# Two-layer graph network with pooled attention after an on-chip eigendecomposition

A Trainium2 kernel in raw Bass, and a series of changes to it. Each change is traced through the code, then its result is given.

The first part works on the adjacency matrix: a loop over N - 2 columns, then `ROUNDS` = 6 rounds in which DVE runs leaf sweeps interleaved with sign counting, helped by PE, ACT and Pool, to obtain the matrices the layers use. The second part pushes T = 256 items (128 graphs, two layers) through a pipeline in which step s works on items X = s, Y = s - 1 and Z = s - 2. PE writes matmul results into the PSUM banks `b_a` to `b_w` and the two-bank `b_f`; ACT and DVE evacuate them into SBUF tiles with two, four or eight slots, and Pool does part of the scaling. Engines are ordered only by semaphores: `reached` waits for item t as the value t + 1 and emits no wait when that value is not positive. In the sweeps, `q` raises `chainq` once per instruction of a group and makes DVE wait for the whole group before the next one is issued.

## The inputs

The reference program's inputs, by name, type and shape:

~~~text
x: float32 [128, 120, 512]
adj: float32 [120, 120]
L0_gnn_W1: float32 [512, 128]
L0_gnn_b1: float32 [128]
L0_gnn_W2: float32 [128, 512]
L0_gnn_b2: float32 [512]
L0_gnn_g_w: float32 [128, 120]
L0_gnn_g_b: float32 [128]
L0_gnn_th_w: float32 [128, 120]
L0_gnn_th_b: float32 [128]
L0_gnn_ph_w: float32 [128, 120]
L0_gnn_ph_b: float32 [128]
L0_gnn_wo_w: float32 [120, 128]
L0_gnn_wo_b: float32 [120]
L0_gnn_bn_gamma: float32 [120]
L0_gnn_bn_beta: float32 [120]
L0_gnn_bn_mean: float32 [120]
L0_gnn_bn_var: float32 [120]
L1_gnn_W1: float32 [512, 128]
L1_gnn_b1: float32 [128]
L1_gnn_W2: float32 [128, 512]
L1_gnn_b2: float32 [512]
L1_gnn_g_w: float32 [128, 120]
L1_gnn_g_b: float32 [128]
L1_gnn_th_w: float32 [128, 120]
L1_gnn_th_b: float32 [128]
L1_gnn_ph_w: float32 [128, 120]
L1_gnn_ph_b: float32 [128]
L1_gnn_wo_w: float32 [120, 128]
L1_gnn_wo_b: float32 [120]
L1_gnn_bn_gamma: float32 [120]
L1_gnn_bn_beta: float32 [120]
L1_gnn_bn_mean: float32 [120]
L1_gnn_bn_var: float32 [120]
~~~

## The kernel

This version passes the check below. Parts that the changes do not touch are left out, as marked.

~~~python
import numpy as np
import concourse.bass as bass
from concourse import mybir
from contextlib import ExitStack
F32 = mybir.dt.float32
I32 = mybir.dt.int32
ALU = mybir.AluOpType
ACT = mybir.ActivationFunctionType
AX = mybir.AxisListType
GRAPHS, N, DIN, HID = 128, 120, 512, 128
LN_EPS = BN_EPS = 1e-5
NC = DIN // 128
NPOOL = DIN // 2
ROWCH = DIN // 128
LEVELS = [15, 30, 60, 120]
NL = len(LEVELS)
LEAF = LEVELS[0]
LEAVES = N // LEAF
POINTS = 16
ROUNDS = 6
LANES = NL * POINTS
SWEEPS_ROUND = 5
SWEEPS = ROUNDS * SWEEPS_ROUND
MORE = 2 * LEAF
EPS = 2.0 ** -24
# ... lines 26 to 50 left out
def build(nc, ins, out):
    T = 2 * GRAPHS
    BODY = 16
    LEAD = 4
    TURNS = (T - LEAD) // BODY
    TABLES = {n: a.shape for n, a in shape_constants().items()}
    with ExitStack() as ctx:
        def sb(name, *shape):
            return ctx.enter_context(nc.sbuf_tensor("sb_" + name, list(shape), F32))
        def psum(name, cols):
            return ctx.enter_context(nc.psum_tensor("ps_" + name, [128, cols], F32))
        def sem(name):
            return ctx.enter_context(nc.semaphore("s_" + name))
        tab = {n: sb("tab_" + n, *s) for n, s in TABLES.items()}
        ident = tab["ident"]
        def levels(t, inner=N):
            return t[0:N, :].rearrange("p (a b) -> p a b", b=inner)
        adj = sb("adj", N, N)
        IAQ = sb("IAQ", N, 3 * N)
# ... lines 70 to 79 left out
        SEGH = LEAF + 2
# ... lines 81 to 86 left out
        NF = 2 * NL
# ... lines 88 to 92 left out
        NJ = NL - 1
# ... lines 94 to 115 left out
        undone, undone_int = sb("undone", B, 1), ctx.enter_context(nc.sbuf_tensor("sb_undone_int", [B, 1], I32))
        root, unit, de = sb("root", B, 1), sb("unit", B, 1), sb("de", B, 2, 2)
        cs2, csr, csf = sb("cs2", B, 2, n15), sb("csr", B, 2, n15), sb("csf", B, SWEEPS_ROUND, 3, n15)
        vleaf, vleafg, ovl, ov, ovs = (sb("vleaf", N, n15), sb("vleafg", N, n15 * LEAVES), sb("ovl", N, n15 * n15),
                                       sb("ov", N, n15), sb("ovs", N, n15))
        U, UTI = sb("U", N, N), sb("UTI", N, N)
        w = []
        for L in range(2):
            w.append(dict(W1=sb(f"W1_{L}", 128, NC, HID), W2=sb(f"W2_{L}", HID, DIN),
                          gT=sb(f"gT_{L}", N + 1, HID), pT=sb(f"pT_{L}", N + 1, HID), th=sb(f"th_{L}", HID, N + 1),
                          woT=sb(f"woT_{L}", HID, N), b1=sb(f"b1_{L}", HID, 1), b2=sb(f"b2_{L}", N, DIN),
                          shift=sb(f"shift_{L}", N, 1), ushift=sb(f"ushift_{L}", N, 1), g=sb(f"g_{L}", HID, N), p=sb(f"p_{L}", HID, N),
                          wo=sb(f"wo_{L}", N, HID), col=sb(f"col_{L}", N, 8)))
        SLOTS = 8
        xs = sb("xs", N, SLOTS, DIN)
        h, aggT, h1, x2 = sb("h", N, 2, DIN), sb("aggT", 128, 2, NC * N), sb("h1", HID, 2, N), sb("x2", 128, 4, DIN)
        phi, gp = sb("phi", HID, 2, NPOOL), sb("gp", HID, 2, NPOOL)
        key, val = sb("key", N + 1, 2, NPOOL), sb("val", 128, 2, 2 * N)
        prob, probT = sb("prob", 128, 2, ROWCH, NPOOL), sb("probT", 128, 2, 2, DIN)
        nmax, rsum, rinv = sb("nmax", 128, 2, ROWCH), sb("rsum", 128, 2, ROWCH), sb("rinv", 128, 2, ROWCH)
        bst, mv, ln, expo = sb("bst", N, 2, 6), sb("mv", N, 2, 2), sb("ln", N, 2, 4), sb("expo", 128, 1)
        lneps = sb("lneps", N, 1)
        b_a, b_h, b_c, b_e, b_u, b_w = (psum(n, 512) for n in "ahceuw")
        b_f = psum("f", 1024)
        p_bc, p_row, p_up, p_t, p_o = b_a, b_h, b_c, b_e, b_u
        names = """loaded wloaded chain chainP chainq chainm sturm points xd signs signprod counted cntread
            ones deg adjT dinvdiag dinvrow matrix colsq norm2 norm headA headA_sb xA headQ headQ_sb xQ qrow yrow outerA outerQ Qready
            diagin diagrow vecs vecsT bars barsrow vecsT_sb overlap passin passout final finalT finalT_sb spectrum basis nsq nrt
            leafq1 leafr1 leafq2 leafr2 leafq3 leafr3 leafcs leafz leafend leafflag leafmore leafspread rotchain lnchain bnchain
            bnscale woscaled wT wready
            stats lnr h agg aggT h1p h1 x2p x2 phip phi gpp gp keyp key valp val f nmax exp rinv pna pnb pt pta ptb out x"""
        S = {n: sem(n) for n in names.split()}
        s_in = [sem(f"in{i}") for i in range(SLOTS)]
        s_out = [sem(f"out{i}") for i in range(SLOTS)]
        LOADS = len(TABLES) + 1
        WLOADS = 2 * 16
        block = ctx.enter_context(nc.Block())
        BESIDE = [[0], [1, 2], [3], [4, 5], [6, 7]]
        def layer(t):
            return (t % 8) // 4
        def slot(t):
            return ((t % 16) // 8) * 4 + t % 4
        def on(base, t):
            return not isinstance(base, int) or 0 <= t < T
        def reached(eng, s, base, t):
            v = base + t + 1
            if not isinstance(v, int) or v > 0:
                eng.wait_ge(S[s], v)
        def run_items(eng, step):
            for s in range(LEAD):
                step(0, s)
            with eng.Fori(0, TURNS * BODY, BODY) as base:
                for s in range(LEAD, LEAD + BODY):
                    step(base, s)
            for s in range(LEAD + TURNS * BODY, T + 2):
                step(0, s)
        @block.sync
        def _(sp):
            for name in TABLES:
                sp.dma_start(tab[name][:, :], ins["tab_" + name]).then_inc(S["loaded"], 16)
            sp.dma_start(adj[:, :], ins["adj"]).then_inc(S["loaded"], 16)
            col = lambda ap: ap.rearrange("(p a) -> p a", a=1)
            row = lambda ap: ap.rearrange("(a p) -> a p", a=1)
            for L in range(2):
                W, g = w[L], (lambda k: ins[f"L{L}_gnn_{k}"])
                for dst, src in (
# ... lines 182 to 196 left out
                        (W["col"][:, 4:5], col(g("bn_var")))):
                    sp.dma_start(dst, src).then_inc(S["wloaded"], 16)
            for b in range(SLOTS):
                sp.dma_start(xs[:, b, :], ins["x"][b]).then_inc(s_in[b], 16)
            def graph(ap, i):
                return ap[i] if isinstance(i, int) else ap[bass.ds(i, 1)].rearrange("a n d -> (a n) d")
            def store(G, b):
                sp.wait_ge(S["x"], 16 * G + (b // 4) * 8 + 4 + b % 4 + 1)
                sp.dma_start(graph(out, SLOTS * G + b), xs[:, b, :]).then_inc(s_out[b], 16)
            def reload(G, b):
                sp.wait_ge(s_out[b], 16 * G + 16)
                sp.dma_start(xs[:, b, :], graph(ins["x"], SLOTS * G + SLOTS + b)).then_inc(s_in[b], 16)
            EIGHTS = GRAPHS // SLOTS
# ... lines 210 to 220 left out
        def _(pe):
            mm, transpose = nc.tensor.matmul, nc.tensor.transpose
            pe.wait_ge(S["loaded"], 16 * LOADS)
            pe.wait_ge(S["ones"], 1)
            mm(p_bc[0:N, 0:1], adj[:, :], ones[0:N, 0:1], start=True, stop=True).then_inc(S["deg"], 1)
# ... lines 226 to 229 left out
            with pe.Fori(0, N - 2, 2) as even:
                for k in (even, even + 1):
# ... lines 232 to 241 left out
                    pe.wait_ge(S["yrow"], k + 1)
                    mm(b_f[0:N, 0:N], tv[:, :], vwy[:, 2 * N:3 * N], start=True, stop=True).then_inc(S["outerQ"], 1)
            pe.wait_ge(S["diagin"], 1)
            mm(p_bc[0:N, 0:3 * N], ones[0:N, 0:N], diag6[:, 0:3 * N], start=True, stop=True).then_inc(S["diagrow"], 1)
            pe.sem_inc(S["counted"], 1)
            with pe.Fori(0, ROUNDS * LEAVES, LEAVES) as base:
                for seg in range(LEAVES):
                    pe.wait_ge(S["signprod"], base + seg + 2)
                    if seg == 0:
                        pe.wait_ge(S["cntread"], base + 1)
                    for j in range(LEAF):
                        last = mm(b_w[0:N, seg * LANES:(seg + 1) * LANES], ident[0:N, 0:N], chg[:, j * LANES:(j + 1) * LANES],
                                  start=(j == 0), stop=(j == LEAF - 1))
                    last.then_inc(S["counted"], 1)
            pe.wait_ge(S["leafflag"], 1)
            mm(p_t[0:B, 0:1], ones[0:B, 0:B], undone[:, :], start=True, stop=True).then_inc(S["leafflag"], 1)
# ... lines 258 to 280 left out
            pe.wait_ge(S["basis"], 1)
            pe.wait_ge(S["wloaded"], 16 * WLOADS)
            for L in range(2):
                pe.wait_ge(S["woscaled"], L + 1)
# ... lines 285 to 291 left out
            def step(base, s):
                X, Y, Z = s, s - 1, s - 2
# ... lines 294 to 300 left out
                if on(base, Z):
                    reached(pe, "x", base, Z - 1)
                    mm(b_u[0:N, :], UTI[:, :], x2[0:N, Z % 4, :], start=True, stop=False)
                if on(base, X):
                    reached(pe, "aggT", base, X)
                    reached(pe, "key", base, X - 2)
                    for c in range(NC):
                        last = mm(b_h[0:HID, 0:N], w[layer(X)]["W1"][:, c, :], aggT[:, X % 2, c * N:(c + 1) * N],
                                  start=(c == 0), stop=(c == NC - 1))
                    last.then_inc(S["h1p"], 1)
                if on(base, Y):
                    reached(pe, "x2", base, Y)
                    if on(base, X):
                        reached(pe, "aggT", base, X)
                    mm(b_a[0:HID, :], w[layer(Y)]["pT"][:, :], x2[0:N + 1, Y % 4, :], start=True,
                       stop=True).then_inc(S["phip"], 1)
                if on(base, X):
                    reached(pe, "h1", base, X)
                    mm(b_c[0:N, :], h1[:, X % 2, :], w[layer(X)]["W2"][:, :], start=True, stop=True).then_inc(S["x2p"], 1)
                if on(base, Y):
                    reached(pe, "gp", base, Y - 1)
                    mm(b_e[0:HID, :], w[layer(Y)]["gT"][:, :], x2[0:N + 1, Y % 4, :], start=True,
                       stop=True).then_inc(S["gpp"], 1)
                if on(base, Z):
                    for half, s_norm in enumerate(("pna", "pnb")):
                        reached(pe, s_norm, base, Z)
                        for c in range(ROWCH):
                            last = transpose(b_f[:, half * 512 + c * 128:half * 512 + (c + 1) * 128],
                                             prob[:, Z % 2, c, half * 128:(half + 1) * 128], ident[:, :])
                        last.then_inc(S["pt"], 1)
                if on(base, Y):
                    reached(pe, "phi", base, Y)
                    if on(base, X):
                        reached(pe, "h1", base, X)
                    mm(b_h[0:N + 1, 0:NPOOL], w[layer(Y)]["th"][:, :], phi[:, Y % 2, :], start=True,
                       stop=True).then_inc(S["keyp"], 1)
                if on(base, Z):
                    reached(pe, "pta", base, Z)
                    reached(pe, "val", base, Z)
                    mm(b_u[0:N, :], val[:, Z % 2, 0:N], probT[:, Z % 2, 0, :], start=False, stop=False)
                if on(base, Y):
                    reached(pe, "gp", base, Y)
                    reached(pe, "val", base, Y - 1)
                    for c in range(2):
                        last = mm(b_w[:, c * N:(c + 1) * N], gp[:, Y % 2, c * 128:(c + 1) * 128], w[layer(Y)]["woT"][:, :],
                                  start=True, stop=True)
                    last.then_inc(S["valp"], 1)
                if on(base, Z):
                    reached(pe, "ptb", base, Z)
                    mm(b_u[0:N, :], val[:, Z % 2, N:2 * N], probT[:, Z % 2, 1, :], start=False,
                       stop=True).then_inc(S["out"], 1)
                if on(base, Y):
                    reached(pe, "key", base, Y)
                    if on(base, Z):
                        reached(pe, "pta", base, Z)
                        reached(pe, "ptb", base, Z)
                    for c in range(ROWCH):
                        last = mm(b_f[:, c * NPOOL:(c + 1) * NPOOL], x2[0:N + 1, Y % 4, c * 128:(c + 1) * 128],
                                  key[:, Y % 2, :], start=True, stop=True)
                    last.then_inc(S["f"], 1)
            run_items(pe, step)
        @block.scalar
        def _(act):
            A = nc.scalar.activation
            act.wait_ge(S["matrix"], 1)
            with act.Fori(0, N - 2, 2) as even:
                for k in (even, even + 1):
                    act.wait_ge(S["norm2"], k + 1)
                    A(scr[0:1, 0:1], p_bc[0:1, 0:1], ACT.Sqrt, bias=scr[0:1, 15:16]).then_inc(S["norm"], 1)
                    act.wait_ge(S["headA"], k + 1)
                    A(hrows[:, 0:N], p_row[0:1, 0:N], ACT.Copy).then_inc(S["headA_sb"], 1)
# ... lines 372 to 375 left out
            def cosines(k):
                act.wait_ge(S["leafq3"], k + 1)
                A(csr[:, :, :], cs2[:, :, :], ACT.Sqrt).then_inc(S["leafr3"], 1)
            def roots(k):
                act.wait_ge(S["leafq1"], k + 1)
                A(root[:, :], qc[:, 4:5], ACT.Sqrt, scale=0.25, bias=picked[:, 1:2]).then_inc(S["leafr1"], 1)
                act.wait_ge(S["leafq2"], k + 1)
                A(unit[:, :], qc[:, 32:33], ACT.Sqrt).then_inc(S["leafr2"], 1)
            with act.Fori(0, ROUNDS) as r:
                for i, segs in enumerate(BESIDE):
                    cosines(SWEEPS_ROUND * r + i)
                    roots(SWEEPS_ROUND * r + i)
                    for seg in segs:
                        act.wait_ge(S["sturm"], LEAVES * r + seg + 1)
                        act.wait_ge(S["signprod"], LEAVES * r + seg + 1)
                        A(sgn_b[:, :], hist[:, seg % 2, 1:, :].rearrange("p a b -> p (a b)"), ACT.Sign).then_inc(S["signs"], 1)
            cosines(SWEEPS)
            act.wait_ge(S["nsq"], 1)
# ... lines 394 to 396 left out
            with act.If(some > 0):
                act.sem_inc(S["leafr1"], 1)
                act.sem_inc(S["leafr2"], 1)
                with act.Fori(0, MORE) as j:
                    cosines(j + (SWEEPS + 1))
                    roots(j + (SWEEPS + 1))
                cosines(SWEEPS + 1 + MORE)
            act.wait_ge(S["wloaded"], 16 * WLOADS)
            def relu_h(base, t):
                reached(act, "lnr", base, t)
                reached(act, "agg", base, t - 2)
                A(h[:, t % 2, :], xs[:, slot(t), :], ACT.Relu, bias=ln[:, t % 2, 2:3],
                  scale=ln[:, t % 2, 1:2]).then_inc(S["h"], 1)
            relu_h(0, 0)
            def step(base, s):
                X, Y, Z = s, s - 1, s - 2
                if on(base, X):
                    reached(act, "agg", base, X)
                    reached(act, "h1p", base, X - 2)
                    A(aggT[:, X % 2, :], b_a[:, 0:NC * N], ACT.Copy).then_inc(S["aggT"], 1)
                def hidden():
                    reached(act, "h1p", base, X)
                    reached(act, "x2p", base, X - 2)
                    A(h1[:, X % 2, :], b_h[0:HID, 0:N], ACT.Relu, bias=w[layer(X)]["b1"][:, :]).then_inc(S["h1"], 1)
                if on(base, Z):
                    reached(act, "nmax", base, Z)
                    for c in range(ROWCH):
                        last = A(prob[:, Z % 2, c, :], b_f[:, c * NPOOL:(c + 1) * NPOOL], ACT.Exp,
                                 bias=nmax[:, Z % 2, c:c + 1], accum_out=rsum[:, Z % 2, c:c + 1])
                        if c == ROWCH - 2 and on(base, X):
                            hidden()
                    last.then_inc(S["exp"], 1)
                elif on(base, X):
                    hidden()
                if on(base, Z):
                    act.wait_ge(S["pt"], 2 * (base + Z) + 1)
                    reached(act, "out", base, Z - 2)
                    A(probT[:, Z % 2, 0, :], b_f[:, 0:512], ACT.Copy).then_inc(S["pta"], 1)
                if on(base, s + 1):
                    relu_h(base, s + 1)
                if on(base, Y):
                    reached(act, "keyp", base, Y)
                    reached(act, "f", base, Y - 2)
                    A(key[:, Y % 2, :], b_h[0:N + 1, 0:NPOOL], ACT.Copy).then_inc(S["key"], 1)
                    reached(act, "valp", base, Y)
                    reached(act, "out", base, Y - 2)
                    A(val[:, Y % 2, :], b_w[:, 0:2 * N], ACT.Copy).then_inc(S["val"], 1)
            run_items(act, step)
        @block.gpsimd
        def _(pool):
            P = nc.gpsimd
            n = [0]
            def then(ins):
                n[0] += 1
                ins.then_inc(S["chainP"], 1)
                pool.wait_ge(S["chainP"], n[0])
            then(P.memset(expo[:, :], -0.5))
            then(P.memset(lneps[:, :], LN_EPS))
            pool.wait_ge(S["deg"], 2)
            then(P.tensor_tensor(scr[:, 5:6], scr[:, 3:4], expo[0:N, :], ALU.pow))
            pool.sem_inc(S["deg"], 1)
            pool.wait_ge(S["wloaded"], 16 * WLOADS)
            for L in range(2):
                col = w[L]["col"]
# ... lines 461 to 483 left out
            def points_less_diagonal(seg):
                xd4 = xd[:, seg % 2].rearrange("p k (a b) -> p k a b", b=POINTS)
                P.tensor_tensor(xd4, x3.unsqueeze(1).to_broadcast([N, LEAF, NL, POINTS]),
                                D4[:, :, seg * LEAF:(seg + 1) * LEAF].rearrange("p l k -> p k l").unsqueeze(3).to_broadcast([N, LEAF, NL, POINTS]),
                                ALU.subtract).then_inc(S["xd"], 1)
            with pool.Fori(0, ROUNDS) as r:
                pool.wait_ge(S["points"], r + 1)
                points_less_diagonal(1)
                for i, segs in enumerate(BESIDE):
                    if segs is not BESIDE[-1]:
                        rotate(SWEEPS_ROUND * r + i, i)
                    for seg in segs:
                        k = LEAVES * r + seg
                        pool.wait_ge(S["signs"], k + 3)
                        pool.wait_ge(S["counted"], k + 1)
                        P.tensor_tensor(chg[:, :], sgn_b[:, LANES:], sgn_b[:, :LEAF * LANES], ALU.mult).then_inc(S["signprod"], 1)
                        if seg + 2 < LEAVES:
                            points_less_diagonal(seg + 2)
# ... lines 502 to 509 left out
            def ln_scale(base, t):
                pool.sem_clear(S["lnchain"])
                reached(pool, "stats", base, t)
                reached(pool, "h", base, t - 2)
                q = t % 2
                P.tensor_tensor(ln[:, q, 0:1], mv[:, q, 1:2], lneps[:, :], ALU.add).then_inc(S["lnchain"], 1)
                pool.wait_ge(S["lnchain"], 1)
                P.tensor_tensor(ln[:, q, 1:2], ln[:, q, 0:1], expo[0:N, :], ALU.pow).then_inc(S["lnchain"], 1)
                pool.wait_ge(S["lnchain"], 2)
                P.tensor_tensor(ln[:, q, 3:4], mv[:, q, 0:1], ln[:, q, 1:2], ALU.mult).then_inc(S["lnchain"], 1)
                pool.wait_ge(S["lnchain"], 3)
                P.tensor_scalar(ln[:, q, 2:3], ln[:, q, 3:4], -1.0, None, ALU.mult).then_inc(S["lnr"], 1)
            ln_scale(0, 0)
            def step(base, s):
                Z = s - 2
                if on(base, Z):
                    reached(pool, "rinv", base, Z)
                    P.tensor_tensor(prob[:, Z % 2, :, 0:128], prob[:, Z % 2, :, 0:128],
                                    rinv[:, Z % 2, :].unsqueeze(2).to_broadcast([128, ROWCH, 128]),
                                    ALU.mult).then_inc(S["pna"], 1)
                if on(base, s + 1):
                    ln_scale(base, s + 1)
            run_items(pool, step)
        @block.vector
        def _(dve):
            V = nc.vector
            TT, TS, STT, reduce, copy = V.tensor_tensor, V.tensor_scalar, V.scalar_tensor_tensor, V.tensor_reduce, V.tensor_copy
            n = [0]
            def then(*group):
                for i in group:
                    i.then_inc(S["chain"], 1)
                n[0] += len(group)
                dve.wait_ge(S["chain"], n[0])
            def fresh_chain():
                dve.sem_clear(S["chain"])
                n[0] = 0
            idN = ident[0:N, 0:N]
            V.memset(ones[:, :], 1.0).then_inc(S["ones"], 1)
            then(V.memset(scr[:, 15:16], 1e-30))
            dve.wait_ge(S["loaded"], 16 * LOADS)
            then(reduce(scr[:, 1:2], adj[:, :], AX.X, ALU.add), TT(tA[:, :], adj[:, :], idN, ALU.mult))
            then(reduce(scr[:, 2:3], tA[:, :], AX.X, ALU.add))
# ... lines 552 to 567 left out
            R = lambda j: scr[0:1, j:j + 1]
            def column_below(k):
                column, mask, head = Amat[:, bass.ds(k, 1)], tab["below"][:, bass.ds(k, 1)], ident[0:N, bass.ds(k + 1, 1)]
                then(STT(colsq[:, 0:1], column, mask, column, ALU.mult, ALU.mult),
                     TT(colsq[:, 1:2], column, head, ALU.mult), TT(xcol[:, :], column, mask, ALU.mult), copy(hcol[:, :], head))
                dve.sem_inc(S["colsq"], 1)
# ... lines 574 to 612 left out
            def all4(t):
                return t[:, :].unsqueeze(1).to_broadcast([N, NL, N])
# ... lines 615 to 630 left out
            C = lambda j: qc[:, j:j + 1]
# ... lines 632 to 649 left out
            LAST = n15 - 1
            Dscl, Es = DE[:, 0, 0:n15], DE[:, 1, :]
            E2s, mL, mL1 = Es[:, 1:n15 + 1], two2[:, 1:n15 + 1], two2[:, 0:n15]
            def where(out, mask, data):
                return V.copy_predicated(out, mask.bitcast(I32), data)
            def wide(c):
                return c.to_broadcast([B, n15])
            nq, nm = [0], [0]
            def q(*group):
                for i in group:
                    i.then_inc(S["chainq"], 1)
                nq[0] += len(group)
                yield
                dve.wait_ge(S["chainq"], nq[0])
            def m(*group):
                for i in group:
                    i.then_inc(S["chainm"], 1)
                nm[0] += len(group)
                yield
                dve.wait_ge(S["chainm"], nm[0])
            def rotations(k, b=0):
                dve.wait_ge(S["leafr3"], k + 1)
                dve.wait_ge(S["leafz"], k + 1)
                return [TT(x15[:, :], csr[:, 0, :], scos[:, :], ALU.mult), TT(csf[:, b, 1, :], csr[:, 1, :], ssin[:, :], ALU.mult),
                        STT(csf[:, b, 2, :], csr[:, 1, :], -1.0, ssin[:, :], ALU.mult, ALU.mult)]
            def sweep(k, b=0):
                yield from q(TT(t15[:, 0:LAST], d[:, 0:LAST], d[:, 1:n15], ALU.mult))
                yield from q(STT(kb[:, 0:LAST], t15[:, 0:LAST], -1.0, t15[:, 0:LAST], ALU.mult, ALU.max))
                yield from q(STT(small[:, 0:LAST], kb[:, 0:LAST], EPS * EPS, e2[:, 0:LAST], ALU.mult, ALU.is_ge),
                             STT(nots[:, 0:LAST], kb[:, 0:LAST], EPS * EPS, e2[:, 0:LAST], ALU.mult, ALU.is_lt))
                yield from q(TT(ka[:, :], nots[:, :], pos[:, :], ALU.mult), TT(kb[:, :], small[:, :], pos[:, :], ALU.mult))
                yield from q(reduce(lo_i[:, :], ka[:, :], AX.X, ALU.min), *rotations(k, b))
                yield from q(STT(ka[:, :], pos[:, :], lo_i[:, :], kb[:, :], ALU.is_gt, ALU.mult),
                             STT(pick[:, 0:3, :], pos[:, :].unsqueeze(1).to_broadcast([B, 3, n15]), lo_i[:, :], W3[:, :, :],
# ... lines 684 to 687 left out
                dve.sem_inc(S["leafcs"], 1)
                yield from q(reduce(picked[:, :], pick[:, :, :], AX.X, ALU.add), reduce(hi_i[:, :], ka[:, :], AX.X, ALU.min))
                d_l, e2_l, se_l, d_l1 = [picked[:, j:j + 1] for j in range(4)]
                yield from q(TT(C(0), d_l1, d_l, ALU.subtract), TT(C(2), d_l1, d_l, ALU.add), TS(dd[:, :], d, d_l, None, ALU.subtract),
                             TS(lt_h[:, :], pos[:, :], hi_i[:, :], None, ALU.is_lt), TS(at_h[:, :], pos[:, :], hi_i[:, :], None, ALU.is_equal),
                             TS(gt_h[:, :], pos[:, :], hi_i[:, :], None, ALU.is_gt), TT(two[:, :], hi_i[:, :], lo1[:, :], ALU.is_equal))
                yield from q(TT(C(4), C(0), C(0), ALU.mult), TT(dd[:, :], dd[:, :], dd[:, :], ALU.mult), TS(C(1), C(0), 0.5, None, ALU.mult),
                             TS(C(5), C(0), 0.0, -0.5, ALU.is_ge, ALU.add), TT(win[:, :], ge_l[:, :], lt_h[:, :], ALU.mult))
                dve.sem_inc(S["leafq1"], 1)
                yield from q(TS(C(5), C(5), 2.0, None, ALU.mult), TT(dd[:, :], dd[:, :], e2, ALU.add), TT(inwin[:, :], win[:, :], at_h[:, :], ALU.max),
                             TT(e2w[:, :], e2, win[:, :], ALU.mult))
                yield from q(STT(C(6), C(5), 1e-30, C(1), ALU.mult, ALU.add), TT(dd[:, :], dd[:, :], inwin[:, :], ALU.mult))
                yield from q(reduce(C(31), dd[:, :], AX.X, ALU.max), TS(C(30), two[:, :], -1.0, 1.0, ALU.mult, ALU.add))
                dve.wait_ge(S["leafr1"], k + 1)
                yield from q(TS(C(6), root[:, :], C(5), C(6), ALU.mult, ALU.add), TS(C(31), C(31), 0.5, 1e-30, ALU.mult, ALU.max))
                yield from q(V.reciprocal(C(7), C(6)), V.reciprocal(C(32), C(31)))
                dve.sem_inc(S["leafq2"], 1)
                yield from q(TS(C(9), C(7), e2_l, d_l, ALU.mult, ALU.subtract), TS(E2s, e2w[:, :], C(32), None, ALU.mult), copy(Dscl[:, :], gt_h[:, :]),
                             copy(dprev[:, 1:n15], d[:, 0:LAST]), TT(C(10), C(6), C(6), ALU.mult))
                dve.wait_ge(S["leafr2"], k + 1)
                yield from q(TS(nd[:, :], d, C(9), unit[:, :], ALU.add, ALU.mult), TS(C(8), C(9), -1.0, None, ALU.mult),
                             TT(C(33), C(31), unit[:, :], ALU.mult), TS(inwin2[:, :], inwin[:, :], C(30), None, ALU.mult), copy(dbase[:, :], d))
                yield from q(where(Dscl[:, :], inwin[:, :], nd[:, :]), where(dprev[:, :], at_l[:, :], wide(C(8))),
                             TS(maskA[:, :], inwin2[:, :], C(33), None, ALU.mult))
                beside = [
                    lambda: (TT(C(11), C(10), e2_l, ALU.add), TT(C(14), C(1), dirn[:, :], ALU.mult), TS(C(15), C(2), 0.0, -0.5, ALU.is_ge, ALU.add)),
                    lambda: (TS(C(11), C(11), 1e-36, None, ALU.max), TS(C(14), C(14), 0.0, -0.5, ALU.is_le, ALU.add),
                             TS(C(15), C(15), 2.0, None, ALU.mult)),
                    lambda: (V.reciprocal(C(11), C(11)), TS(C(14), C(14), 2.0, None, ALU.mult), TT(C(26), C(15), dirn[:, :], ALU.mult)),
                    lambda: (TT(C(12), C(10), C(11), ALU.mult), TT(C(13), e2_l, C(11), ALU.mult), TT(C(16), C(14), C(15), ALU.is_equal)),
                    lambda: (TT(C(17), se_l, C(14), ALU.mult), TT(C(26), C(26), root[:, :], ALU.mult), TS(C(3), C(2), 0.5, None, ALU.mult)),
                    lambda: (TT(C(18), C(12), C(13), ALU.subtract), TS(C(22), C(17), 1.0, None, ALU.subtract), TS(C(21), C(17), -1.0, None, ALU.mult)),
                    lambda: (TT(C(27), C(3), C(26), ALU.add), TT(C(28), C(3), C(26), ALU.subtract), TS(C(23), C(21), 1.0, None, ALU.subtract)),
                    lambda: (TT(C(18), C(18), C(16), ALU.mult), TT(C(22), C(22), C(16), ALU.mult), TT(C(23), C(23), C(16), ALU.mult)),
                    lambda: (TT(C(19), C(13), C(18), ALU.add), TT(C(20), C(12), C(18), ALU.subtract), TT(C(24), C(21), C(22), ALU.add)),
                    lambda: (STT(C(25), C(23), 1.0, dirn[:, :], ALU.add, ALU.mult), TS(mL, at_l[:, :], two[:, :], None, ALU.mult),
                             TS(win2[:, :], win[:, :], C(30), None, ALU.mult)),
                    lambda: (TS(C(25), C(25), -1.0, None, ALU.mult), TS(e2w[:, :], e2w[:, :], C(30), None, ALU.mult),
                             where(dbase[:, :], inwin2[:, :], dprev[:, :])),
                    lambda: (where(dbase[:, :], mL, wide(C(27))), TT(e2base[:, :], e2, gt_h[:, :], ALU.mult)),
                    lambda: (where(dbase[:, :], mL1, wide(C(28))), STT(scos[:, :], mL, C(24), win2[:, :], ALU.mult, ALU.add)),
                    lambda: (TT(sew[:, :], se, win2[:, :], ALU.mult), TT(one_less[:, :], win2[:, :], mL, ALU.add)),
                ]
                for i in range(LAST, -1, -1):
# ... lines 732 to 734 left out
                    if i == LAST:
                        yield from q(copy(det[:, LAST:n15], Dscl[:, LAST:n15]), copy(de[:, i % 2, 1:2], Es[:, LAST:n15]))
                    else:
                        yield from q(TT(det[:, i:i + 1], de[:, i % 2, 0:1], de[:, 1 - i % 2, 1:2], ALU.subtract))
                yield from q(TT(det2[:, :], det[:, :], det[:, :], ALU.mult), TS(sgd[:, :], det[:, :], 0.0, -0.5, ALU.is_ge, ALU.add),
                             TT(G15[:, :], det[:, 0:n15], det[:, 1:n15 + 1], ALU.mult),
# ... lines 741 to 758 left out
            def lanes(c):
                return c.unsqueeze(2).to_broadcast([N, NL, POINTS])
            def segment(r, seg):
# ... lines 762 to 765 left out
                H, before = hist[:, seg % 2], hist[:, 1 - seg % 2]
                dve.wait_ge(S["signs"], LEAVES * r + seg + 1)
                fresh = LANES if seg == 0 else POINTS * sum(seg * LEAF % b == 0 for b in LEVELS)
                begin = [V.memset(H[:, 0, 0:fresh], 0.0), V.memset(H[:, 1, 0:fresh], 1.0)]
# ... lines 770 to 779 left out
                if seg:
                    dve.wait_ge(S["xd"], (LEAVES - 1) * r + seg)
                for j in range(LEAF):
                    row = LEAF * seg + j
# ... lines 784 to 792 left out
            def sweeps(first):
                for i in range(SWEEPS_ROUND):
                    yield from sweep(first + i, i)
            def segments(r):
                for seg in range(LEAVES):
                    yield from segment(r, seg)
            with dve.Fori(0, ROUNDS) as r:
# ... lines 800 to 806 left out
                for _ in side:
                    pass
                dve.wait_ge(S["counted"], LEAVES * r + LEAVES + 1)
                then(TT(products[:, :].rearrange("p (s l) -> p s l", l=POINTS), b_w[0:N, :].rearrange("p (s l) -> p s l", l=POINTS),
                        tab["ownseg"][:, :].unsqueeze(2).to_broadcast([N, LEAVES * NL, POINTS]), ALU.mult))
# ... lines 812 to 833 left out
            TINY = 1e-20
# ... lines 835 to 884 left out
            def joins(t):
                return t[:, :].unsqueeze(1).to_broadcast([N, NJ, N])
# ... lines 887 to 920 left out
            SAME = 0.6
# ... lines 922 to 944 left out
            dve.wait_ge(S["bnscale"], 1)
            dve.wait_ge(S["wloaded"], 16 * WLOADS)
            for L in range(2):
                W = w[L]
# ... lines 949 to 956 left out
            def stats(base, t):
                dve.sem_clear(S["bnchain"])
                if layer(t) == 0:
                    dve.wait_ge(s_in[slot(t)], base + 16 * (t // 16) + 16)
                else:
                    reached(dve, "x", base, t - 4)
                reached(dve, "lnr", base, t - 2)
                V.bn_stats(bst[:, t % 2, :], xs[:, slot(t), :]).then_inc(S["bnchain"], 1)
                dve.wait_ge(S["bnchain"], 1)
                V.bn_aggr(mv[:, t % 2, :], bst[:, t % 2, :]).then_inc(S["stats"], 1)
            stats(0, 0)
            pairs = lambda bank: bank[0:HID, :].rearrange("p (m two) -> p m two", two=2)
            def step(base, s):
                X, Y, Z = s, s - 1, s - 2
                if on(base, Z):
                    reached(dve, "exp", base, Z)
                    V.reciprocal(rinv[:, Z % 2, :], rsum[:, Z % 2, :]).then_inc(S["rinv"], 1)
                if on(base, s + 1):
                    stats(base, s + 1)
                if on(base, Z):
                    reached(dve, "rinv", base, Z)
                    TT(prob[:, Z % 2, :, 128:256], prob[:, Z % 2, :, 128:256],
                       rinv[:, Z % 2, :].unsqueeze(2).to_broadcast([128, ROWCH, 128]), ALU.mult).then_inc(S["pnb"], 1)
                if on(base, Y):
                    reached(dve, "phip", base, Y)
                    reached(dve, "keyp", base, Y - 2)
                    reduce(phi[:, Y % 2, :], pairs(b_a), AX.X, ALU.max).then_inc(S["phi"], 1)
                if on(base, X):
                    reached(dve, "x2p", base, X)
                    reached(dve, "out", base, X - 4)
                    TT(x2[0:N, X % 4, :], b_c[0:N, :], w[layer(X)]["b2"][:, :], ALU.add).then_inc(S["x2"], 1)
                if on(base, Y):
                    reached(dve, "gpp", base, Y)
                    reached(dve, "valp", base, Y - 2)
                    reduce(gp[:, Y % 2, :], pairs(b_e), AX.X, ALU.max).then_inc(S["gp"], 1)
                if on(base, Z):
                    dve.wait_ge(S["pt"], 2 * (base + Z) + 2)
                    reached(dve, "out", base, Z - 2)
                    copy(probT[:, Z % 2, 1, :], b_f[:, 512:1024]).then_inc(S["ptb"], 1)
                if on(base, Z):
                    reached(dve, "out", base, Z)
                    STT(xs[:, slot(Z), :], b_u[0:N, :], w[layer(Z)]["ushift"][:, :], xs[:, slot(Z), :],
                        ALU.add, ALU.add).then_inc(S["x"], 1)
                if on(base, Y):
                    reached(dve, "f", base, Y)
                    reached(dve, "exp", base, Y - 2)
                    reduce(nmax[:, Y % 2, :], b_f[:, :].rearrange("p (k m) -> p k m", m=NPOOL), AX.X, ALU.max,
                           negate=True).then_inc(S["nmax"], 1)
            run_items(dve, step)
_INS = ["x", "adj"] + [f"L{L}_gnn_{n}" for L in range(2) for n in
                       ("W1", "b1", "W2", "b2", "g_w", "g_b", "th_w", "th_b", "ph_w", "ph_b", "wo_w", "wo_b",
                        "bn_gamma", "bn_beta", "bn_mean", "bn_var")]
def kernel(**inputs):
    import numpy as _np
    import concourse.bacc as _bacc
# ... lines 1012 to 1016 left out
    aps = {n: nc.dram_tensor(n, a.shape, _mybir.dt.from_np(a.dtype), kind="ExternalInput").ap() for n, a in arrays.items()}
    out = nc.dram_tensor("out_0_dram", (GRAPHS, N, DIN), _mybir.dt.float32, kind="ExternalOutput").ap()
# ... lines 1019 to 1022 left out
~~~

## The check

Each version is built for the chip and then run in the instruction-level simulator with its race detector on. The run must end, and the outputs must be finite and agree with the reference within bounds. A version can fail by a data race (a PSUM bank conflict among them), a semaphore race, a deadlock, NaN or inf, wrong values, a read of memory that it has not written, or a refusal by the build. The simulator fills memory that was never written with NaN and refuses most reads of bytes that still belong to an earlier tile.

## Change 1, to the kernel above

~~~diff
--- before.py
+++ after.py
@@ -317,10 +317,6 @@
                 if on(base, X):
                     reached(pe, "h1", base, X)
                     mm(b_c[0:N, :], h1[:, X % 2, :], w[layer(X)]["W2"][:, :], start=True, stop=True).then_inc(S["x2p"], 1)
-                if on(base, Y):
-                    reached(pe, "gp", base, Y - 1)
-                    mm(b_e[0:HID, :], w[layer(Y)]["gT"][:, :], x2[0:N + 1, Y % 4, :], start=True,
-                       stop=True).then_inc(S["gpp"], 1)
                 if on(base, Z):
                     for half, s_norm in enumerate(("pna", "pnb")):
                         reached(pe, s_norm, base, Z)
@@ -329,6 +325,9 @@
                                              prob[:, Z % 2, c, half * 128:(half + 1) * 128], ident[:, :])
                         last.then_inc(S["pt"], 1)
                 if on(base, Y):
+                    reached(pe, "gp", base, Y - 1)
+                    mm(b_e[0:HID, :], w[layer(Y)]["gT"][:, :], x2[0:N + 1, Y % 4, :], start=True,
+                       stop=True).then_inc(S["gpp"], 1)
                     reached(pe, "phi", base, Y)
                     if on(base, X):
                         reached(pe, "h1", base, X)
@@ -410,24 +409,24 @@
             relu_h(0, 0)
             def step(base, s):
                 X, Y, Z = s, s - 1, s - 2
-                if on(base, X):
+                def copy_aggT():
                     reached(act, "agg", base, X)
                     reached(act, "h1p", base, X - 2)
                     A(aggT[:, X % 2, :], b_a[:, 0:NC * N], ACT.Copy).then_inc(S["aggT"], 1)
-                def hidden():
-                    reached(act, "h1p", base, X)
-                    reached(act, "x2p", base, X - 2)
-                    A(h1[:, X % 2, :], b_h[0:HID, 0:N], ACT.Relu, bias=w[layer(X)]["b1"][:, :]).then_inc(S["h1"], 1)
                 if on(base, Z):
                     reached(act, "nmax", base, Z)
                     for c in range(ROWCH):
                         last = A(prob[:, Z % 2, c, :], b_f[:, c * NPOOL:(c + 1) * NPOOL], ACT.Exp,
                                  bias=nmax[:, Z % 2, c:c + 1], accum_out=rsum[:, Z % 2, c:c + 1])
-                        if c == ROWCH - 2 and on(base, X):
-                            hidden()
+                        if c == 1 and on(base, X):
+                            copy_aggT()
                     last.then_inc(S["exp"], 1)
                 elif on(base, X):
-                    hidden()
+                    copy_aggT()
+                if on(base, X):
+                    reached(act, "h1p", base, X)
+                    reached(act, "x2p", base, X - 2)
+                    A(h1[:, X % 2, :], b_h[0:HID, 0:N], ACT.Relu, bias=w[layer(X)]["b1"][:, :]).then_inc(S["h1"], 1)
                 if on(base, Z):
                     act.wait_ge(S["pt"], 2 * (base + Z) + 1)
                     reached(act, "out", base, Z - 2)
@@ -702,13 +701,13 @@
                 yield from q(TS(C(6), root[:, :], C(5), C(6), ALU.mult, ALU.add), TS(C(31), C(31), 0.5, 1e-30, ALU.mult, ALU.max))
                 yield from q(V.reciprocal(C(7), C(6)), V.reciprocal(C(32), C(31)))
                 dve.sem_inc(S["leafq2"], 1)
-                yield from q(TS(C(9), C(7), e2_l, d_l, ALU.mult, ALU.subtract), TS(E2s, e2w[:, :], C(32), None, ALU.mult), copy(Dscl[:, :], gt_h[:, :]),
+                yield from q(TS(C(9), C(7), e2_l, d_l, ALU.mult, ALU.subtract), TT(E2s, e2w[:, :], wide(C(32)), ALU.mult), copy(Dscl[:, :], gt_h[:, :]),
                              copy(dprev[:, 1:n15], d[:, 0:LAST]), TT(C(10), C(6), C(6), ALU.mult))
                 dve.wait_ge(S["leafr2"], k + 1)
                 yield from q(TS(nd[:, :], d, C(9), unit[:, :], ALU.add, ALU.mult), TS(C(8), C(9), -1.0, None, ALU.mult),
-                             TT(C(33), C(31), unit[:, :], ALU.mult), TS(inwin2[:, :], inwin[:, :], C(30), None, ALU.mult), copy(dbase[:, :], d))
+                             TT(C(33), C(31), unit[:, :], ALU.mult), TT(inwin2[:, :], inwin[:, :], wide(C(30)), ALU.mult), copy(dbase[:, :], d))
                 yield from q(where(Dscl[:, :], inwin[:, :], nd[:, :]), where(dprev[:, :], at_l[:, :], wide(C(8))),
-                             TS(maskA[:, :], inwin2[:, :], C(33), None, ALU.mult))
+                             TT(maskA[:, :], inwin2[:, :], wide(C(33)), ALU.mult))
                 beside = [
                     lambda: (TT(C(11), C(10), e2_l, ALU.add), TT(C(14), C(1), dirn[:, :], ALU.mult), TS(C(15), C(2), 0.0, -0.5, ALU.is_ge, ALU.add)),
                     lambda: (TS(C(11), C(11), 1e-36, None, ALU.max), TS(C(14), C(14), 0.0, -0.5, ALU.is_le, ALU.add),
@@ -985,14 +984,14 @@
                     reached(dve, "x2p", base, X)
                     reached(dve, "out", base, X - 4)
                     TT(x2[0:N, X % 4, :], b_c[0:N, :], w[layer(X)]["b2"][:, :], ALU.add).then_inc(S["x2"], 1)
+                if on(base, Z):
+                    dve.wait_ge(S["pt"], 2 * (base + Z) + 2)
+                    reached(dve, "out", base, Z - 2)
+                    copy(probT[:, Z % 2, 1, :], b_f[:, 512:1024]).then_inc(S["ptb"], 1)
                 if on(base, Y):
                     reached(dve, "gpp", base, Y)
                     reached(dve, "valp", base, Y - 2)
                     reduce(gp[:, Y % 2, :], pairs(b_e), AX.X, ALU.max).then_inc(S["gp"], 1)
-                if on(base, Z):
-                    dve.wait_ge(S["pt"], 2 * (base + Z) + 2)
-                    reached(dve, "out", base, Z - 2)
-                    copy(probT[:, Z % 2, 1, :], b_f[:, 512:1024]).then_inc(S["ptb"], 1)
                 if on(base, Z):
                     reached(dve, "out", base, Z)
                     STT(xs[:, slot(Z), :], b_u[0:N, :], w[layer(Z)]["ushift"][:, :], xs[:, slot(Z), :],
~~~

PE issues the `gpp` matmul after the `prob` transposes, ACT copies `aggT` between Exps and computes `h1` after them, DVE copies `probT` before reducing `gp`, and three `TS` multiplies become `TT` with `wide(...)`. Two things are to be checked: whether the reordered waits on `aggT`, `exp`, `pt`, `gpp` and `gp` form no cycle, and whether each `wide(...)` operand yields the product its scalar gave.

ACT opens a step with `reached(act, "nmax", base, Z)`, and DVE raised that item's `nmax` at the end of the step before. `copy_aggT` follows Exp 1, and the last Exp raises `exp`. On PE, `h1p` and `phip` need `aggT`; ACT's Relu needs `h1p`, and `x2p` needs `h1`. DVE takes `exp`, raises `pnb`, then consumes `phip` and `x2p`, which PE issues ahead of the transposes. The transposes need `pna` and `pnb`. DVE's copy needs `pt` at 2Z + 2 and `out` of item Z - 2. The `gpp` matmul needs `gp` of item Y - 1, raised a step earlier, and the reduction behind the copy feeds `valp`. Each wait points backwards, so no circle closes.

`wide` broadcasts `qc[:, j:j + 1]` to `[B, n15]`, so every column of a row meets that row's scalar. `C(32)` is written one group before its reader, `C(30)` four, `C(33)` one, and every `q` group ends in a `chainq` wait. Each fp32 product therefore has the factors the scalar form had.

Verdict: it passes the check.

Result: the version passed the check.

## Change 2, on top of change 1

This one passes the check and is taken as given; a later change starts from it.

~~~diff
--- before.py
+++ after.py
@@ -701,13 +701,13 @@
                 yield from q(TS(C(6), root[:, :], C(5), C(6), ALU.mult, ALU.add), TS(C(31), C(31), 0.5, 1e-30, ALU.mult, ALU.max))
                 yield from q(V.reciprocal(C(7), C(6)), V.reciprocal(C(32), C(31)))
                 dve.sem_inc(S["leafq2"], 1)
-                yield from q(TS(C(9), C(7), e2_l, d_l, ALU.mult, ALU.subtract), TT(E2s, e2w[:, :], wide(C(32)), ALU.mult), copy(Dscl[:, :], gt_h[:, :]),
+                yield from q(TS(C(9), C(7), e2_l, d_l, ALU.mult, ALU.subtract), TS(E2s, e2w[:, :], C(32), None, ALU.mult), copy(Dscl[:, :], gt_h[:, :]),
                              copy(dprev[:, 1:n15], d[:, 0:LAST]), TT(C(10), C(6), C(6), ALU.mult))
                 dve.wait_ge(S["leafr2"], k + 1)
                 yield from q(TS(nd[:, :], d, C(9), unit[:, :], ALU.add, ALU.mult), TS(C(8), C(9), -1.0, None, ALU.mult),
-                             TT(C(33), C(31), unit[:, :], ALU.mult), TT(inwin2[:, :], inwin[:, :], wide(C(30)), ALU.mult), copy(dbase[:, :], d))
+                             TT(C(33), C(31), unit[:, :], ALU.mult), TS(inwin2[:, :], inwin[:, :], C(30), None, ALU.mult), copy(dbase[:, :], d))
                 yield from q(where(Dscl[:, :], inwin[:, :], nd[:, :]), where(dprev[:, :], at_l[:, :], wide(C(8))),
-                             TT(maskA[:, :], inwin2[:, :], wide(C(33)), ALU.mult))
+                             TS(maskA[:, :], inwin2[:, :], C(33), None, ALU.mult))
                 beside = [
                     lambda: (TT(C(11), C(10), e2_l, ALU.add), TT(C(14), C(1), dirn[:, :], ALU.mult), TS(C(15), C(2), 0.0, -0.5, ALU.is_ge, ALU.add)),
                     lambda: (TS(C(11), C(11), 1e-36, None, ALU.max), TS(C(14), C(14), 0.0, -0.5, ALU.is_le, ALU.add),
~~~

## Change 3, on top of change 2

~~~diff
--- before.py
+++ after.py
@@ -984,6 +984,10 @@
                     reached(dve, "x2p", base, X)
                     reached(dve, "out", base, X - 4)
                     TT(x2[0:N, X % 4, :], b_c[0:N, :], w[layer(X)]["b2"][:, :], ALU.add).then_inc(S["x2"], 1)
+                if on(base, Y):
+                    reached(dve, "gpp", base, Y)
+                    reached(dve, "valp", base, Y - 2)
+                    reduce(gp[:, Y % 2, :], pairs(b_e), AX.X, ALU.max).then_inc(S["gp"], 1)
                 if on(base, Z):
                     dve.wait_ge(S["pt"], 2 * (base + Z) + 2)
                     reached(dve, "out", base, Z - 2)
~~~

On DVE, a reduction of `b_e` into `gp`, with its waits and its increment, is added before the `probT` copy, and the existing one after the copy stays. Two things are to be checked: whether PE's waits on `gp` still match the number of increments per item, and whether every write of `gp[:, Y % 2, :]` is ordered against the `valp` matmuls that read it.

PE has two waits on `S["gp"]`: `reached(pe, "gp", base, Y - 1)` asks for Y and `reached(pe, "gp", base, Y)` asks for Y + 1. DVE now raises `gp` twice per item, so item 0 alone brings it to 2. In step 2 the `valp` wait for item 1 asks for 2 and can pass with `gp[:, 1, :]` still unwritten. The counts no longer match, but an earlier step already breaks.

In step 1, Y is 0 and Z is -1, so neither the `probT` copy nor its `pt` wait is emitted, and the two reductions are neighbours on DVE. Both wait for `gpp` at 1, `valp` of item -2 gives no wait, and both write `gp[:, 0, :]`. DVE's last wait on its own work is the `bnchain` wait in `stats`, ahead of both; none looks at `S["gp"]`. The second write is unordered against the first, a data race met before item 0's `valp` matmuls, which need the first reduction finished. While `b_e` still holds item 0, both writes carry equal maxima, so the graver fault is the surplus counts.

Verdict: it fails with a data race.

Result: the version failed with a data race.

~~~text
RaceCondition: Single-core race (core 0)
WRITE(sb_gp) without proper synchronization with prior op WRITE(sb_gp) which is DVE instruction #9697, but this WRITE is only synchronized with DVE instructions through #9693.
Prior Instruction I-7760 : DVE TensorReduce wait:S[s_gpp]>=1 out=[dt.float32@sb_gp_set:[[512, 128], [1, 256]]] in=[dt.float32@ps_e_set:[[512, 128], [2, 256], [1, 2]]] op=AluOpType.max axis=AxisListType.X  update:S[s_gp]++1
Current Instruction I-7762 : DVE TensorReduce wait:S[s_gpp]>=1 out=[dt.float32@sb_gp_set:[[512, 128], [1, 256]]] in=[dt.float32@ps_e_set:[[512, 128], [2, 256], [1, 2]]] op=AluOpType.max axis=AxisListType.X  update:S[s_gp]++1
~~~

## Change 4, to the kernel above

~~~diff
--- before.py
+++ after.py
@@ -329,6 +329,9 @@
                                              prob[:, Z % 2, c, half * 128:(half + 1) * 128], ident[:, :])
                         last.then_inc(S["pt"], 1)
                 if on(base, Y):
+                    reached(pe, "gp", base, Y - 1)
+                    mm(b_e[0:HID, :], w[layer(Y)]["gT"][:, :], x2[0:N + 1, Y % 4, :], start=True,
+                       stop=True).then_inc(S["gpp"], 1)
                     reached(pe, "phi", base, Y)
                     if on(base, X):
                         reached(pe, "h1", base, X)
~~~

On PE, a matmul into `b_e` that waits on `gp` and raises `gpp` is added between the `prob` transposes and the `keyp` matmul, and the earlier one stays. Two things are to be checked: whether every write of `b_e` is ordered against DVE's reduction of it into `gp`, and whether DVE's wait on `gpp` still matches the number of increments per item.

`b_e` is `psum("e", 512)`: 512 fp32 columns, one 2 KiB bank on 128 partitions. In step 1, Y is 0 and Z is -1, so the transposes are not emitted and PE's two matmuls into `b_e` are neighbours. Their wait `reached(pe, "gp", base, Y - 1)` computes 0 and emits nothing. DVE's reduction waits for `gpp` at 1, which the first matmul supplies. DVE's earlier waits, on `phip` and `x2p`, concern matmuls that PE issues ahead of both, and `valp` of item -2 gives no wait. Nothing orders the second write against DVE's read of that bank. The page "PSUM — Partial Sum Buffer" of the Trainium skill states that a TensorE write meeting a VectorE read in one bank and quadrant raises a collision and corrupts the read, so equal values do not excuse it.

`gpp` now rises twice per item and stands at 2 after item 0. Item 1's reduction asks for 2, so it can pass before item 1's matmuls. That second fault belongs to step 2; the bank conflict of item 0 is met first.

Verdict: it fails with a data race.

Result: the version failed with a data race.

~~~text
PsumBankConflict: PSUM bank conflict (core 0): DVE READ(ps_e) and the earlier PE WRITE(ps_e) both use PSUM bank 3, partitions 0-31, and nothing orders them: the earlier instruction is PE instruction #1714 and engine DVE is only synchronized with PE instructions through #1713. Two engines may not access one 2048-byte PSUM bank within the same 32-partition quadrant at the same time, reads included and whether or not their bytes overlap (here partitions 0-127 on PE and 0-127 on DVE): the bank is one single-ported RAM per partition and the hardware does not arbitrate. On trn2 the NEFF runs to completion and NRT reports TRAINIUM_NC_ERROR_TYPE_PSUM_COLLISION (NRT_EXEC_COMPLETED_WITH_ERR, code 1004), a colliding read can return corrupted data and a colliding Activation or DVE write is mostly dropped; measured for every pairing of a PE write, an Activation read or write and a DVE read or write in one block, clean across quadrants and across banks. Order the two with a semaphore wait, or put them on different banks. (neuron-cc's scheduler fences such pairs, in a pass concourse does not run; Tile serializes the accesses to each PSUM bank.)
[cut]
~~~
